# A change to a kernel

A Trainium2 kernel in Tile. Each change is traced through the code before it is run; then its result is given, and at the end why.

## The inputs

From the reference program:

~~~python
kernel_name = 'mk_conv_preact_d4_conv_nhwc96_7db3f0'
~~~

The reference program's inputs, by name, type and shape:

~~~text
x: float32 [8, 48, 48, 96]
L0_conv_in_proj_w: float32 [384, 96]
L0_conv_conv_w: float32 [192, 1, 3, 3]
L0_conv_conv_b: float32 [192]
L0_conv_x_proj_weight: float32 [4, 38, 192]
L0_conv_dt_projs_weight: float32 [4, 192, 6]
L0_conv_dt_projs_bias: float32 [4, 192]
L0_conv_A_logs: float32 [768, 16]
L0_conv_Ds: float32 [768]
L0_conv_out_norm_w: float32 [192]
L0_conv_out_norm_b: float32 [192]
L0_conv_out_proj_w: float32 [96, 192]
L1_conv_W1: float32 [384, 96]
L1_conv_b1: float32 [384]
L1_conv_W2: float32 [96, 384]
L1_conv_b2: float32 [96]
L1_conv_coef: float32 [384, 3]
L2_conv_in_w: float32 [4, 96, 384]
L2_conv_conv_w: float32 [4, 192, 4]
L2_conv_conv_b: float32 [4, 192]
L2_conv_xproj_w: float32 [4, 192, 38]
L2_conv_dt_w: float32 [4, 6, 192]
L2_conv_dt_b: float32 [4, 192]
L2_conv_A_log: float32 [4, 192, 16]
L2_conv_Dp: float32 [4, 192]
L2_conv_outp_w: float32 [4, 192, 96]
L2_conv_out_w: float32 [384, 96]
L2_conv_out_b: float32 [96]
L3_conv_in_proj_w: float32 [384, 96]
L3_conv_conv_w: float32 [192, 1, 3, 3]
L3_conv_conv_b: float32 [192]
L3_conv_x_proj_w: float32 [4, 38, 192]
L3_conv_dt_projs_w: float32 [4, 192, 6]
L3_conv_dt_projs_b: float32 [4, 192]
L3_conv_A_logs: float32 [768, 16]
L3_conv_Ds: float32 [768]
L3_conv_ln_g: float32 [192]
L3_conv_ln_b: float32 [192]
L3_conv_out_proj_w: float32 [96, 192]
~~~

## The kernel

This version passes the check below. Parts that the changes do not touch are left out, as marked.

~~~python
from contextlib import ExitStack
import numpy as np
import concourse.bass as bass
import concourse.tile as tile
from concourse import mybir
from concourse._compat import with_exitstack
F32 = mybir.dt.float32
AF = mybir.ActivationFunctionType
ALU = mybir.AluOpType
PSUM = bass.MemoryType.PSUM
DRAM = bass.MemoryType.DRAM
H, W, C = 48, 48, 96
L = H * W
DH = 96
NS = 16
NK = 4
R = 6
NBC = 2 * NS + R
P = 128
SEG = 48
BLKS = [(0, 10), (10, 10), (20, 10), (30, 10), (40, 8)]
BMAX = 480
WMAX = BMAX + 1
NG = 8
ORDER = [(0, sg) for sg in range(4)] + [(1, sg) for sg in range(3, -1, -1)]
LOAD_BC = (2, 3, 6, 7)
LOAD_DD = (3, 4)
NBUF = 6
UP = 96
UG = 73
UR = 7
NM = 3
FAR = 1e30
CH = 96
ON_POOL = {1: 1, 3: 2, 5: 1, 7: 2}
DIRS_SS = [(False, False), (True, False), (False, True), (True, True)]
DIRS_L2 = [(False, False), (False, True), (True, False), (True, True)]
def seq(t, col):
    if len(t.shape) == 2:
        return t.rearrange("p (h w) -> p w h" if col else "p (h w) -> p h w", w=W)
    return t.rearrange("p a (h w) -> p a w h" if col else "p a (h w) -> p a h w", w=W)
def rows(t, n):
    return t[:, :n].rearrange("p (r s) -> p r s", s=SEG)
class Block:
    def __init__(self, job, k, blk, first, last, rev):
        self.job, self.k, self.blk, self.first, self.last, self.rev = job, k, blk, first, last, rev
        self.r0, self.nr = BLKS[blk]
        self.n = self.nr * SEG
    def columns(self, restart):
        self.m = self.n + (0 if restart else 1)
        self.col = None if restart else self.n if self.rev else 0
        at = 0 if restart or self.rev else 1
        self.at = slice(at, at + self.n)
@with_exitstack
def vss_stack_kernel(ctx: ExitStack, tc: tile.TileContext, i: dict, out: bass.AP):
# ... lines 56 to 58 left out
    const = ctx.enter_context(tc.tile_pool(name="const", bufs=1))
    dram = ctx.enter_context(tc.tile_pool(name="dram", bufs=1, space=DRAM))
    small = ctx.enter_context(tc.tile_pool(name="small", bufs=1))
    def images(name):
        return [dram.tile([C, L], F32, tag=f"{name}{b}", name=f"{name}{b}") for b in range(nb)]
    x1, x2, x3 = images("x1"), images("x2"), images("x3")
    def weights(pool, names):
        w = {}
        for name in names:
            shape = list(i[name].shape)
            w[name] = pool.tile(shape, F32, tag=f"w_{name}", name=f"w_{name}")
            nc.sync.dma_start(w[name], i[name])
        return w
    wc = weights(const, ("gmat", "ident", "red"))
    eps5 = const.tile([P, 1], F32, tag="eps5", name="eps5")
    nc.gpsimd.memset(eps5, 1e-5)
    ones = const.tile([DH, 1], F32, tag="ones", name="ones")
    nc.gpsimd.memset(ones, 1.0 / (2 * DH))
    mean = const.tile([DH, DH], F32, tag="mean", name="mean")
    nc.gpsimd.memset(mean, 1.0 / (2 * DH))
    def negexp(a):
        nc.scalar.activation(a, a, AF.Exp)
        nc.scalar.mul(a, a, -1.0)
    def broadcast(pool, name):
        n = i[name].shape[1]
        t = pool.tile([DH, n], F32, tag=f"w_{name}", name=f"w_{name}")
        nc.sync.dma_start(t, i[name].to_broadcast([DH, n]))
        return t
    def group_norm(x, into, psum, behind=lambda step: step()):
        got = {}
        yield from norm_scale(x, got, psum, behind)
        for r0, nr in BLKS:
            nc.scalar.activation(into(r0, nr), x[:, r0:r0 + nr, :], AF.Identity, bias=got["shift"], scale=got["rs"])
            yield
    def norm_scale(x, got, psum, behind=lambda step: step()):
        def mean_of(v):
            def run():
                got["p"] = psum()
                nc.tensor.matmul(got["p"][:C, :1], lhsT=wc["gmat"], rhs=v, start=True, stop=True)
            behind(run)
        st = small.tile([C, 6, nc.vector.BN_STATS_DIM], F32, tag="st", name="st")
        for n in range(6):
            nc.vector.bn_stats(st[:, n, :], x[:, 8 * n:8 * n + 8, :])
            if n % 2:
                yield
        mv = small.tile([C, 2], F32, tag="mv", name="mv")
        nc.vector.bn_aggr(mv, st)
        yield
        mean_of(mv[:, 0:1])
        yield
        gm = small.tile([C, 1], F32, tag="gm", name="gm")
        nc.vector.tensor_copy(gm, got["p"][:C, :1])
        dev = small.tile([C, 1], F32, tag="dev", name="dev")
        nc.vector.tensor_sub(dev, mv[:, 0:1], gm)
        nc.vector.tensor_mul(dev, dev, dev)
        nc.vector.tensor_add(dev, dev, mv[:, 1:2])
        for _ in range(7):
            yield
        mean_of(dev)
        yield
        rs = small.tile([C, 1], F32, tag="rs", name="rs", bufs=2)
        nc.scalar.activation(rs, got["p"][:C, :1], AF.Sqrt, bias=eps5[:C])
        yield
        nc.vector.reciprocal(rs, rs)
        shift = small.tile([C, 1], F32, tag="shift", name="shift", bufs=2)
        nc.vector.scalar_tensor_tensor(shift, gm, -1.0, rs, ALU.mult, ALU.mult)
        got["rs"], got["shift"] = rs, shift
        yield
    def scans(dirs, restart, a, pools, ps, stage1, opening, done, side, tail):
# ... lines 128 to 134 left out
        carry = pools["carry"].tile([P, 24], F32, tag="carry", name="carry")
        zero = pools["carry"].tile([P, 6], F32, tag="zero", name="zero")
# ... lines 137 to 140 left out
        def load_dd(b, half):
            t = pools["dd"].tile([P, 3 * 2 * WMAX], F32, tag="dd", name="dd")
            nc.sync.dma_start(t[:, :6 * b.m], b.dd[half].unsqueeze(1).to_broadcast([32, 4, 6 * b.m]))
            b.got[half] = t[:, :6 * b.m].rearrange("p (g t m) -> p g t m", g=3, t=2)
        def load_bc(t):
            b, slot = blocks[t // NG], t % NG
            sg = ORDER[slot][1]
            other = t - slot + NG - 1 - slot
            n = min(free, key=lambda n: free[n])
            free[n] = other
            r = pools["bc"].tile([P, 2 * BMAX], F32, tag=f"bc{n}", name=f"bc{n}")
            rows4 = b.bcd[8 * sg:8 * sg + 8, :].rearrange("(s w) n -> s (w n)", w=2)
            nc.sync.dma_start(r[:, :2 * b.n], rows4.unsqueeze(0).to_broadcast([32, 4, 2 * b.n]))
            bcs[t] = bcs[other] = r[:, :2 * b.n].rearrange("p (w n) -> p w n", w=2)
        def copy_b(t):
            if t >= NG * len(blocks):
                return
            b, slot = blocks[t // NG], t % NG
            if slot == NG // 2:
                bps[t] = bps[t - 1]
                return
            bps[t] = ps("b", 1)
            nc.scalar.copy(bps[t][:, :b.n], bcs[t][:, 0, :b.n])
        def units(tile, b, lo, hi):
            return tile[:, lo * b.m:hi * b.m].rearrange("p (u m) -> p u m", m=b.m)
        def make_dbu(t, engine):
# ... lines 167 to 169 left out
            if t // 2 not in dbus:
                dbus[t // 2] = pools["dbu"].tile([P, 6 * WMAX], F32, tag="dbu", name="dbu")
# ... lines 172 to 179 left out
        def bring(t):
            if t >= nt or restart:
                return
            b, q = turns[t]
            o = units(dbus[t], b, 0, 6)[:, :, b.col]
            nc.scalar.copy(o, zero if b.first else carry[:, 6 * q:6 * q + 6])
        def make_da(t, pair):
            if t >= nt:
                return
            b, q = turns[t]
            da = ps("da", 2, 1024)
            das[t, pair] = da
            for u in (2 * pair, 2 * pair + 1):
                half, sg = ORDER[2 * q + u // 3]
                ci = half * 12 + sg * 3 + u % 3
                at = (u - 2 * pair) * b.m
                nc.scalar.activation(da[:, at:at + b.m], b.got[half][:, u % 3, 0, :], AF.Exp, scale=a[:, b.k, ci:ci + 1])
        def scan(t, pair):
            b, q = turns[t]
            da = das.pop((t, pair))[:, :2 * b.m]
            db = dbus[t][:, 2 * pair * b.m:(2 * pair + 2) * b.m]
            if b.rev:
                da, db = da[:, ::-1], db[:, ::-1]
            nc.vector.tensor_tensor_scan(db, da, db, 0.0, ALU.mult, ALU.add)
        def keep(t, sub):
            b, q = turns[t]
            if b.last or restart:
                return
            last = b.at.start if b.rev else b.at.stop - 1
            nc.scalar.copy(carry[:, 6 * q + 3 * sub:6 * q + 3 * sub + 3], units(dbus[t], b, 3 * sub, 3 * sub + 3)[:, :, last])
        def make_hc(t, sub):
            b, q = turns[t]
            n = b.n
            h = units(dbus[t], b, 3 * sub, 3 * sub + 3)[:, :, b.at]
            nc.gpsimd.tensor_mul(h, h, bcs.pop(2 * t + sub)[:, 1, :n].unsqueeze(1).to_broadcast([P, 3, n]))
        def finish(at):
            while ends:
                b, half = ends.pop()
                for n, step in done(b, half, ys.pop((b, half))):
                    later.setdefault(at + n, []).append(step)
        def reduce(t, sub):
            b, q = turns[t]
            n = b.n
            half, slot = q // 2, 2 * (q % 2) + sub
            if slot == 0:
                ys[b, half] = ps("y", 1)
                lhsT, rhs = opening(b, half)
                nc.tensor.matmul(ys[b, half][:DH, :n], lhsT=lhsT, rhs=rhs, start=True, stop=False)
            y = ys[b, half]
            hc = units(dbus[t], b, 3 * sub, 3 * sub + 3)
            for g in range(3):
                nc.tensor.matmul(y[32 * g:32 * g + 32, :n], lhsT=wc["red"], rhs=hc[:, g, b.at], start=False, stop=(slot == 3))
            if slot == 3:
                ends.append((b, half))
            if sub == 1:
                dbus.pop(t)
        steps = {}
        def plan(b, at):
            b.got = {}
            sources(b, pools)
            for n, step in stage1(b).items():
                steps.setdefault(at + n, []).append(step)
        def run(t):
            for step in steps.pop(t, []):
                step()
        for n, b in enumerate(blocks[:2]):
            plan(b, NG * (n - 2))
        for t in range(-2 * NG, 0):
            run(t)
        for half in range(2):
# ... lines 250 to 252 left out
        for n in range(2):
            copy_b(n)
            make_dbu(n, nc.vector)
            make_dbu(n, nc.gpsimd)
        copy_b(2)
        bring(0)
        make_da(0, 0)
        beside = None
        def aside(at):
            for step in later.pop(at, []):
                step()
            nblk, slot = at // NG + 1, at % NG
            if nblk < len(blocks):
                if slot in LOAD_BC:
                    load_bc(NG * nblk + LOAD_BC.index(slot))
                if slot in LOAD_DD:
                    load_dd(blocks[nblk], LOAD_DD.index(slot))
# ... lines 270 to 316 left out
    def scan_pools(stack):
        def pool(name, bufs, **kw):
            return stack.enter_context(tc.tile_pool(name=name, bufs=bufs, **kw))
        ps = pool("ps", 1, space=PSUM)
        def psum(tag, bufs, n=512):
            return ps.tile([P, n], F32, tag=tag, name=f"ps_{tag}", bufs=bufs)
        pools = {"dd": pool("dd", 3), "bc": pool("bc", 1), "dbu": pool("dbu", 4),
                 "carry": pool("carry", 1), "dds": pool("dds", 1), "bcl": pool("bcl", 1),
                 "dr": pool("dr", 4, space=DRAM)}
        return pools, psum
    def sources(b, pools):
        b.dd = [pools["dr"].tile([32, 6 * b.m], F32, tag=f"dd{half}_{b.n}", name=f"dd{half}") for half in range(2)]
        b.bcd = pools["dr"].tile([2 * NS, b.n], F32, tag=f"bcd_{b.n}", name="bcd")
    def store_dd(b, half):
        nc.sync.dma_start(b.dd[half].rearrange("j (g m) -> g j m", g=3), b.dds[:, half, :2 * b.m])
    def sizes(b, half):
        t = b.dds[:, half]
        return [t[:, n * b.m:(n + 1) * b.m][:, b.at] for n in range(2)]
    def make_du(b, half, u):
        n = b.n
        dt, du = sizes(b, half)
        nc.gpsimd.tensor_mul(rows(du, n), rows(dt, n), u)
        if b.col is None:
            at = SEG - 1 if b.rev else 0
            nc.gpsimd.memset(rows(dt, n)[:, :, at:at + 1], FAR)
        else:
            nc.gpsimd.memset(b.dds[:, half, :2 * b.m].rearrange("p (t m) -> p t m", t=2)[:, :, b.col:b.col + 1], FAR)
    def ss2d(l, xin, xout, b0=0):
        stack = ExitStack()
        pools, ps = scan_pools(stack)
        def pool(name, bufs, **kw):
            return stack.enter_context(tc.tile_pool(name=name, bufs=bufs, **kw))
        wt, big, zp, lnp, xio = pool("wt", 1), pool("big", 3), pool("z", 1), pool("ln", 2), pool("xio", 2)
        zdr = pool("zdr", 3, space=DRAM)
        w = weights(wt, [f"{l}_{n}" for n in ("in", "cb", "xp", "dtb", "a", "d", "nw", "nb", "out")])
        dtw = wt.tile([NBC, NK, 2, DH], F32, tag="dtw", name="dtw")
        nc.sync.dma_start(dtw[2 * NS:], i[f"{l}_dtw"])
        a = w[f"{l}_a"]
        negexp(a)
        dsum = wt.tile([DH, 2], F32, tag="dsum", name="dsum")
        nc.vector.tensor_reduce(dsum, w[f"{l}_d"], mybir.AxisListType.X, ALU.add)
        dskip = wt.tile([DH, 2, DH], F32, tag="dskip", name="dskip")
        for half in range(2):
            nc.scalar.activation(dskip[:, half, :], wc["ident"], AF.Identity, scale=dsum[:, half:half + 1])
        taps = broadcast(wt, f"{l}_cw").rearrange("p (t e) -> p t e", t=9)
        nc.vector.tensor_mul(taps, taps, w[f"{l}_in"][:, :2 * DH].unsqueeze(1).to_broadcast([DH, 9, 2 * DH]))
        wnb = wt.tile([DH, 2, C], F32, tag="wnb", name="wnb")
        for half in range(2):
            nc.scalar.activation(wnb[:, half, :], w[f"{l}_out"][:, half, :], AF.Identity, scale=w[f"{l}_nb"][:, half:half + 1])
        xpad = wt.tile([C, H + 2, W + 2], F32, tag="xpad", name="xpad")
        nc.gpsimd.memset(xpad, 0.0)
        us, yss, zs = {}, {}, {}
        def side_psum():
            return ps("side", 1)
        def front(b):
            x = xpad[:, 1:1 + H, 1:1 + W]
            yield from group_norm(x, lambda r0, nr: xpad[:, 1 + r0:1 + r0 + nr, 1:1 + W], side_psum)
        def load_x(b):
            nc.sync.dma_start(xpad[:, 1:1 + H, 1:1 + W], seq(xin[b], False))
        def conv(b):
            us[b] = big.tile([DH, 2, L], F32, tag="big", name="u")
            zs[b] = zdr.tile([DH, 2, L], F32, tag="z", name="zd")
            for r0, nr in BLKS:
                n = nr * SEG
                for half in range(2):
                    pu = side_psum()
                    for slot in range(7):
                        for tap in ((0,), (1, 2), (3,), (4, 5), (6,), (7, 8), ())[slot]:
                            dy, dx = tap // 3, tap % 3
                            nc.tensor.matmul(pu[:DH, :n], lhsT=taps[:, tap, half * DH:(half + 1) * DH],
                                             rhs=xpad[:, r0 + dy:r0 + dy + nr, dx:dx + W],
                                             start=(tap == 0), stop=(tap == 8))
                        if slot == 6:
                            pz = ps("s1", 1)
                            nc.tensor.matmul(pz[:DH, :n], lhsT=w[f"{l}_in"][:, (2 + half) * DH:(3 + half) * DH],
                                             rhs=xpad[:, 1 + r0:1 + r0 + nr, 1:1 + W], start=True, stop=True)
                        yield
                    s = slice(r0 * W, r0 * W + n)
                    nc.scalar.activation(us[b][:, half, s], pu[:DH, :n], AF.Silu, bias=w[f"{l}_cb"][:, half:half + 1])
                    z = zp.tile([DH, BMAX], F32, tag="z", name="z")
                    nc.scalar.activation(z[:, :n], pz[:DH, :n], AF.Silu)
                    yield
                    nc.sync.dma_start(zs[b][:, half, s], z[:, :n])
        def post(b):
            y = yss[b]
            var = small.tile([CH, L // CH], F32, tag="var", name="var")
            for r0, nr in BLKS:
                n = nr * SEG
                s = slice(r0 * W, r0 * W + n)
                pm = side_psum()
                for half in range(2):
                    nc.tensor.matmul(pm[:DH, :n], lhsT=mean, rhs=y[:, half, s], start=(half == 0), stop=(half == 1))
                yield
                yc = y[:, :, s]
                nc.vector.tensor_sub(yc, yc, pm[:DH, :n].unsqueeze(1).to_broadcast([DH, 2, n]))
                yield
                sq = lnp.tile([DH, 2, BMAX], F32, tag="sq", name="sq", bufs=1)
                nc.scalar.activation(sq[:, :, :n], yc, AF.Square)
                yield
                pv = side_psum()
                for c in range(n // CH):
                    for half in range(2):
                        nc.tensor.matmul(pv[:CH, c:c + 1], lhsT=sq[:, half, c * CH:(c + 1) * CH], rhs=ones,
                                         start=(half == 0), stop=(half == 1))
                yield
                nc.vector.tensor_copy(var[:, r0 * W // CH:(r0 * W + n) // CH], pv[:CH, :n // CH])
                yield
            nc.scalar.activation(var, var, AF.Sqrt, bias=eps5[:CH])
# ... lines 425 to 427 left out
            for r0, nr in BLKS:
                n = nr * SEG
                s = slice(r0 * W, r0 * W + n)
                z = lnp.tile([DH, 2, BMAX], F32, tag="zin", name="zin", bufs=1)
                nc.sync.dma_start(z[:, :, :n], zs[b][:, :, s])
                xi = xio.tile([C, BMAX], F32, tag="xi", name="xi")
# ... lines 434 to 476 left out
        def stage1(b):
            n = b.n
            u = seq(us[b.job], dirs[b.k][0])[:, :, b.r0:b.r0 + b.nr, :]
            got = {}
            def raw(half):
                got["p"] = ps("s1", 1)
                nc.tensor.matmul(got["p"][:DH, :n], lhsT=dtw[2 * NS:, b.k, half, :], rhs=b.bcl[2 * NS:, :n],
                                 start=True, stop=True)
            def biased(half):
                nc.scalar.activation(sizes(b, half)[0], got["p"][:DH, :n], AF.Identity,
                                     bias=w[f"{l}_dtb"][:, b.k, half:half + 1])
            def s0():
                got["p"] = ps("s1", 1)
                for half in range(2):
                    nc.tensor.matmul(got["p"][:NBC, :n], lhsT=w[f"{l}_xp"][:, b.k, half, :], rhs=u[:, half],
                                     start=(half == 0), stop=(half == 1))
            def s1():
                b.bcl = pools["bcl"].tile([NBC, BMAX], F32, tag="bcl", name="bcl")
                nc.scalar.copy(b.bcl[:, :n], got["p"][:NBC, :n])
            def s3():
                nc.sync.dma_start(b.bcd, b.bcl[:2 * NS, :n])
                b.dds = pools["dds"].tile([DH, 2, 2 * WMAX], F32, tag="dds", name="dds")
                biased(0)
            def s5():
                biased(1)
                both = b.dds[:, :, b.at]
                nc.scalar.activation(both, both, AF.Softplus)
            def du(half):
                return lambda: make_du(b, half, u[:, half])
            def store(half):
                return lambda: store_dd(b, half)
            return {0: s0, 1: s1, 2: lambda: raw(0), 3: s3, 4: lambda: raw(1), 5: s5, 6: du(0), 7: du(1),
                    NG + 1: store(0), NG + 2: store(1)}
        def so_far(b, half):
            if b.job not in yss:
                yss[b.job] = big.tile([DH, 2, L], F32, tag="big", name="ysum")
            return seq(yss[b.job][:, half], dirs[b.k][0])[:, b.r0:b.r0 + b.nr, :]
        def opening(b, half):
            if b.k == 0:
                return dskip[:, half, :], us[b.job][:, half, b.r0 * W:b.r0 * W + b.n]
            return wc["ident"], so_far(b, half)
        def done(b, half, y):
            nc.scalar.copy(so_far(b, half), rows(y[:DH], b.n))
            return []
        dirs = DIRS_SS
        load_x(0)
        for _ in front(0):
            pass
        for _ in conv(0):
            pass
        scans(dirs, False, a, pools, ps, stage1, opening, done, side, [])
        for _ in post(nb - 1):
            pass
        stack.close()
    def lines(xin, xout):
        stack = ExitStack()
        pools, ps = scan_pools(stack)
        def pool(name, bufs, **kw):
            return stack.enter_context(tc.tile_pool(name=name, bufs=bufs, **kw))
        wt, xpool, up, gp = pool("wt", 1), pool("x", 2), pool("u", 3), pool("gated", 1)
        w = weights(wt, [f"l2_{n}" for n in ("inz", "cb", "xp", "dtb", "a", "d", "outb")])
        dtw = wt.tile([NBC, NK, 2, DH], F32, tag="dtw", name="dtw")
        nc.sync.dma_start(dtw[2 * NS:], i["l2_dtw"])
        a = w["l2_a"]
        negexp(a)
        taps = broadcast(wt, "l2_cw").rearrange("p (k t e) -> p k t e", k=NK, t=4)
        diag = wt.tile([DH, NK, 2, DH], F32, tag="diag", name="diag")
        wo = wt.tile([DH, NK, 2, C], F32, tag="wo", name="wo")
        wl = {}
        for name in ("l2_outpt", "l2_out", "l2_inu"):
            shape = i[name].shape
            t = pools["dbu"].tile([P, 6 * WMAX], F32, tag="dbu", name="dbu")
            t = t[:shape[0], :int(np.prod(shape[1:]))]
            nc.sync.dma_start(t, i[name].rearrange("p k h c -> p (k h c)" if len(shape) == 4 else "p k c -> p (k c)"))
            wl[name] = t.rearrange("p (k h c) -> p k h c" if len(shape) == 4 else "p (k c) -> p k c",
                                   **dict(zip("kh", shape[1:-1])))
        for k in range(NK):
            nc.vector.tensor_mul(taps[:, k], taps[:, k], wl["l2_inu"][:, k].unsqueeze(1).to_broadcast([DH, 4, 2 * DH]))
            for half in range(2):
                nc.scalar.activation(diag[:, k, half, :], wc["ident"], AF.Identity, scale=w["l2_d"][:, k, half:half + 1])
                p = ps("s1", 2)
                nc.tensor.matmul(p[:DH, :C], lhsT=wl["l2_outpt"][:, k, half, :], rhs=wl["l2_out"][:, k, :],
                                 start=True, stop=True)
                nc.scalar.copy(wo[:, k, half, :], p[:DH, :C])
        pad, step = 3, W + 3
        xpads = []
        for n in range(2):
            t = wt.tile([C, (H + 2 * pad) * step + 2 * pad], F32, tag=f"xpad{n}", name=f"xpad{n}")
            nc.gpsimd.memset(t, 0.0)
            xpads.append(t)
        xs = {}
        def shift(t, dy, dx):
            at = (pad + dy) * step + pad + dx
            return t[:, at:at + H * step].rearrange("p (h w) -> p h w", w=step)[:, :, :W]
        def load_x(b):
            xs[b] = xpool.tile([C, L], F32, tag="x", name="x")
            nc.sync.dma_start(xs[b], xin[b])
        def front(b, behind=lambda step: step()):
            xp = xpads[b % 2]
            yield from group_norm(seq(xs[b], False), lambda r0, nr: shift(xp, 0, 0)[:, r0:r0 + nr, :], lambda: ps("s1", 2),
                                  behind)
        def stage1(b):
            n = b.n
            col, rev = dirs[b.k]
            xp = xpads[b.job % 2]
            got = {}
            def shifted(off):
                v = shift(xp, off, 0).rearrange("p h w -> p w h") if col else shift(xp, 0, off)
                return v[:, b.r0:b.r0 + b.nr, :]
            def conv(half):
                def run():
                    got["u", half] = ps("s1", 2)
                    for tap in range(4):
                        off = tap - 3 if not rev else 3 - tap
                        nc.tensor.matmul(got["u", half][:DH, :n], lhsT=taps[:, b.k, tap, half * DH:(half + 1) * DH],
                                         rhs=shifted(off), start=(tap == 0), stop=(tap == 3))
                return run
            def s2():
                b.ub = up.tile([DH, 2, BMAX], F32, tag="ub", name="ub")
                for half in range(2):
                    nc.scalar.activation(b.ub[:, half, :n], got["u", half][:DH, :n], AF.Silu,
                                         bias=w["l2_cb"][:, b.k, half:half + 1])
            def s3():
                got["p"] = ps("s1", 2)
                for half in range(2):
                    nc.tensor.matmul(got["p"][:NBC, :n], lhsT=w["l2_xp"][:, b.k, half, :], rhs=b.ub[:, half, :n],
                                     start=(half == 0), stop=(half == 1))
            def s4():
                b.bcl = pools["bcl"].tile([NBC, BMAX], F32, tag="bcl", name="bcl")
                nc.scalar.copy(b.bcl[:, :n], got["p"][:NBC, :n])
            def s5():
                s4()
                for half in range(2):
                    got[half] = ps("s1", 2)
                    nc.tensor.matmul(got[half][:DH, :n], lhsT=dtw[2 * NS:, b.k, half, :], rhs=b.bcl[2 * NS:, :n],
                                     start=True, stop=True)
            def s6():
                nc.sync.dma_start(b.bcd, b.bcl[:2 * NS, :n])
                b.dds = pools["dds"].tile([DH, 2, 2 * WMAX], F32, tag="dds", name="dds")
                for half in range(2):
                    nc.scalar.activation(sizes(b, half)[0], got[half][:DH, :n], AF.Softplus,
                                         bias=w["l2_dtb"][:, b.k, half:half + 1])
            def s7():
                for half in range(2):
                    got["z", half] = ps("s1", 2)
                    nc.tensor.matmul(got["z", half][:DH, :n], lhsT=w["l2_inz"][:, b.k, half * DH:(half + 1) * DH],
                                     rhs=shifted(0), start=True, stop=True)
                make_du(b, 0, rows(b.ub[:, 0], n))
            def s8():
                b.zb = up.tile([DH, 2, BMAX], F32, tag="zb", name="zb")
                for half in range(2):
                    nc.scalar.activation(b.zb[:, half, :n], got["z", half][:DH, :n], AF.Silu)
                make_du(b, 1, rows(b.ub[:, 1], n))
            def store(half):
                return lambda: store_dd(b, half)
            return {1: conv(0), 2: conv(1), 3: s2, 4: s3, 5: s5, 6: s6, 7: s7, 8: s8,
                    NG + 1: store(0), NG + 2: store(1)}
        def opening(b, half):
            return diag[:, b.k, half, :], b.ub[:, half, :b.n]
        gated, tail = {}, []
        def done(b, half, y):
            n = b.n
            if half == 0:
                gated[b] = gp.tile([DH, 2, BMAX], F32, tag="gated", name="gated")
# ... lines 641 to 644 left out
            def project():
                got["o"] = ps("s1", 2)
                t = gated.pop(b)
                for h in range(2):
                    nc.tensor.matmul(got["o"][:C, :n], lhsT=wo[:, b.k, h, :], rhs=t[:, h, :n], start=(h == 0), stop=(h == 1))
            def add():
                xv = seq(xs[b.job], dirs[b.k][0])[:, b.r0:b.r0 + b.nr, :]
                v = rows(got["o"][:C], n)
                if b.k == 0:
                    nc.vector.scalar_tensor_tensor(xv, v, w["l2_outb"], xv, ALU.add, ALU.add)
                else:
                    nc.vector.tensor_add(xv, xv, v)
                if b.k == NK - 1 and b.last:
                    nc.sync.dma_start(xout[b.job], xs[b.job])
            return [(2, project), (3, add)]
        def side(job):
            if job + 1 < nb:
                for _ in range(NG):
                    yield
                load_x(job + 1)
                for _ in range(3 * NG + 2):
                    yield
                yield from front(job + 1, tail.append)
        dirs = DIRS_L2
        load_x(0)
        for _ in front(0):
# ... lines 671 to 673 left out
    def spectral(xin, xout):
        stack = ExitStack()
        def pool(name, bufs, **kw):
            return stack.enter_context(tc.tile_pool(name=name, bufs=bufs, **kw))
        wt, xpool, xtp, xhp, upp, zp, row, pp, dr = (
            pool("wt", 1), pool("x", 4), pool("xt", 1), pool("xh", 1), pool("up", 2), pool("z", 1), pool("row", 2),
            pool("ps", 1, space=PSUM), pool("dr", 2, space=DRAM))
        def ps(tag, bufs):
            return pp.tile([P, 512], F32, tag=tag, name=f"ps_{tag}", bufs=bufs)
        w = weights(wt, ("l1_w1", "l1_w1h", "l1_b1", "l1_w2", "l1_b2", "l1_coef", "upt", "downt"))
        coef, w2 = w["l1_coef"], w["l1_w2"]
        w2q = wt.tile([P, NM, C], F32, tag="w2q", name="w2q")
        w2l = wt.tile([P, NM, C], F32, tag="w2l", name="w2l")
        c01 = wt.tile([P, NM], F32, tag="c01", name="c01")
# ... lines 688 to 692 left out
        wlin = wt.tile([C, C], F32, tag="wlin", name="wlin")
        p = ps("a", 2)
        for m in range(NM):
            nc.tensor.matmul(p[:C, :C], lhsT=w["l1_w1h"][:, m, :], rhs=w2l[:, m, :], start=(m == 0), stop=(m == NM - 1))
        nc.scalar.copy(wlin, p[:C, :C])
        p = ps("a", 2)
        for m in range(NM):
            nc.tensor.matmul(p[:C, :1], lhsT=w2[:, m, :], rhs=c01[:, m:m + 1], start=(m == 0), stop=(m == NM - 1))
        bias = wt.tile([C, 1], F32, tag="bias", name="bias")
        nc.vector.tensor_add(bias, p[:C, :1], w["l1_b2"])
        bands = [(h0, min(UR, UG - h0)) for h0 in range(0, UG, UR)]
        xs, xts, norms, ups, ydd, wls = {}, {}, {}, {}, {}, {}
        def load(b):
            if b >= nb:
                return
            xs[b] = xpool.tile([C, L], F32, tag="x", name="x")
            nc.sync.dma_start(xs[b], xin[b])
            xts[b] = xtp.tile([H, C, W], F32, tag="xt", name="xt")
            nc.sync.dma_start(xts[b], xin[b].rearrange("c (h w) -> h c w", w=W))
        def heighten(b):
            if b >= nb:
                return
            xh = xhp.tile([UG, W, C], F32, tag="xh", name="xh")
            xt = xts.pop(b)
            for n, c0 in enumerate(range(0, C, 10)):
                ncs = min(10, C - c0)
                pu = ps("a", 2)
                nc.tensor.matmul(pu[:UG, :ncs * W], lhsT=w["upt"], rhs=xt[:, c0:c0 + ncs, :], start=True, stop=True)
                o = xh[:, :, c0:c0 + ncs].rearrange("p w c -> p c w")
                v = rows(pu[:UG], ncs * W)
                if n % 2:
                    nc.scalar.copy(o, v)
                else:
                    nc.vector.tensor_copy(o, v)
                yield
            d = dr.tile([UG, W, C], F32, tag="upd", name="upd")
            nc.sync.dma_start(d, xh)
            ups[b] = upp.tile([W, UG, C], F32, tag="up", name="up")
            nc.sync.dma_start(ups[b], d.rearrange("h w c -> w h c"))
        def norm(b):
            if b >= nb:
                return
            norms[b] = {}
            yield from norm_scale(seq(xs[b], False), norms[b], lambda: ps("a", 2))
            wl = row.tile([C, C], F32, tag="wl", name="wl")
            nc.scalar.activation(wl, wlin, AF.Identity, scale=norms[b]["rs"])
            p = ps("a", 2)
            nc.tensor.matmul(p[:C, :1], lhsT=wlin, rhs=norms[b]["shift"], start=True, stop=True)
            bl = row.tile([C, 1], F32, tag="bl", name="bl")
            nc.vector.tensor_add(bl, bias, p[:C, :1])
            wls[b] = wl, bl
            yield
        def lower(b):
            if b < 0:
                return
            z = zp.tile([UG, W, C], F32, tag="z", name="z")
            nc.sync.dma_start(z, ydd.pop(b).rearrange("w h c -> h w c"))
            yield
            x, (wl, bl) = xs.pop(b), wls.pop(b)
            for w0 in range(0, W, 10):
                nw = min(10, W - w0)
                xv = seq(x, True)[:, w0:w0 + nw, :]
                po = ps("a", 2)
                nc.tensor.matmul(po[:C, :nw * H], lhsT=wl, rhs=xv, start=True, stop=False)
                for j in range(nw):
                    nc.tensor.matmul(po[:C, j * H:(j + 1) * H], lhsT=z[:, w0 + j, :], rhs=w["downt"],
                                     start=False, stop=(j == nw - 1))
                nc.vector.scalar_tensor_tensor(xv, rows(po[:C], nw * H), bl, xv, ALU.add, ALU.add)
                yield
            nc.sync.dma_start(xout[b], x)
        xus, hqs, yms = {}, {}, {}
        def widen(b, n):
            h0, nh = bands[n]
            px = ps("a", 2)
            for j in range(nh):
                nc.tensor.matmul(px[:C, j * UG:(j + 1) * UG], lhsT=ups[b][:, h0 + j, :], rhs=w["upt"], start=True, stop=True)
            xus[n] = row.tile([C, UR * UG], F32, tag="xu", name="xu")
            nc.vector.tensor_scalar(xus[n][:, :nh * UG], px[:C, :nh * UG], norms[b]["rs"], norms[b]["shift"], ALU.mult, ALU.add)
        def hidden(n):
            m7 = bands[n][1] * UG
            hqs[n] = row.tile([P, NM, UR * UG], F32, tag="hq", name="hq")
            xu = xus.pop(n)
            for m in range(NM):
                ph = ps("h", 3)
                nc.tensor.matmul(ph[:, :m7], lhsT=w["l1_w1"][:, m * P:(m + 1) * P], rhs=xu[:, :m7], start=True, stop=True)
                nc.scalar.activation(hqs[n][:, m, :m7], ph[:, :m7], AF.Square, bias=w["l1_b1"][:, m:m + 1])
        def narrow(n):
            nh = bands[n][1]
            hq = hqs.pop(n)
            yms[n] = row.tile([UG, UR * C], F32, tag="ym", name="ym")
            for part, j0 in enumerate(range(0, nh, 4)):
                j1 = min(nh, j0 + 4)
                py = ps("y", 3)
                for j in range(j0, j1):
                    for m in range(NM):
                        nc.tensor.matmul(py[:UG, (j - j0) * C:(j - j0 + 1) * C], lhsT=hq[:, m, j * UG:(j + 1) * UG],
                                         rhs=w2q[:, m, :], start=(m == 0), stop=(m == NM - 1))
                if part:
                    nc.scalar.copy(yms[n][:, j0 * C:j1 * C], py[:UG, :(j1 - j0) * C])
                else:
                    nc.vector.tensor_copy(yms[n][:, j0 * C:j1 * C], py[:UG, :(j1 - j0) * C])
        def slim(b, n):
            h0, nh = bands[n]
            ym = yms.pop(n)
            yd = row.tile([W, UR * C], F32, tag="yd", name="yd")
            for part, j0 in enumerate(range(0, nh, 4)):
                j1 = min(nh, j0 + 4)
                pd = ps("y", 3)
                nc.tensor.matmul(pd[:W, :(j1 - j0) * C], lhsT=w["downt"], rhs=ym[:, j0 * C:j1 * C], start=True, stop=True)
                if part:
                    nc.scalar.copy(yd[:, j0 * C:j1 * C], pd[:W, :(j1 - j0) * C])
                else:
                    nc.vector.tensor_copy(yd[:, j0 * C:j1 * C], pd[:W, :(j1 - j0) * C])
            nc.sync.dma_start(ydd[b][:, h0:h0 + nh, :], yd[:, :nh * C].rearrange("p (h c) -> p h c", c=C))
        load(0)
        for g in (heighten(0), norm(0)):
            for _ in g:
                pass
        load(1)
        last = len(bands) - 1
        for b in range(nb):
            ydd[b] = dr.tile([W, UG, C], F32, tag="ydd", name="ydd")
            beside = [lower(b - 1), heighten(b + 1)]
            norming = norm(b + 1)
            for n in range(-1, last + 3):
                if n + 1 <= last:
                    widen(b, n + 1)
                if 0 <= n <= last:
                    hidden(n)
                if 1 <= n <= last + 1:
                    narrow(n - 1)
                if n >= 2:
                    slim(b, n - 2)
                if n >= 0:
                    g = beside[n >= 6]
                    for _ in range(2):
                        next(g, None)
                        next(norming, None)
            for g in (*beside, norming):
                for _ in g:
                    pass
            load(b + 2)
        for _ in lower(nb - 1):
            pass
        stack.close()
# ... lines 838 to 841 left out
def _halves(a):
    a = a.reshape(*a.shape[:-1], 2, DH)
    return np.moveaxis(a, -1, 0)
def _per_chunk(a):
    a = a.reshape(NK, 2, 3, 32, 4, 4)
    return a.transpose(3, 5, 0, 1, 4, 2).reshape(P, NK, 24)
def _bc_first(a):
    bc = a[..., R:].reshape(*a.shape[:-1], 2, NS)
    return np.concatenate([np.moveaxis(bc, -2, -1).reshape(*a.shape[:-1], 2 * NS), a[..., :R]], axis=-1)
def _filters():
    n, m = np.arange(UG, dtype=np.float64), np.arange(H, dtype=np.float64)
    lo = UP // 4
    f = np.arange(-lo, lo + 1)
    wave = np.cos(2 * np.pi * (n[:, None] / UG - 2 * m[None, :] / UP)[..., None] * f)
    up = 2.0 / UP * wave.sum(-1)
    edge = np.where(np.abs(f) == lo, 0.5, 1.0)
    down = 1.0 / UG * (wave * edge).sum(-1)
    return np.float32(up.T), np.float32(down)
def _layouts(v):
    x = v["x"]
# ... lines 862 to 865 left out
    ):
        xp, dtw, dtb, nw, nb = (v[p + n] for n in names)
        d[f"{l}_in"] = v[p + "in_proj_w"].T
        d[f"{l}_cw"] = v[p + "conv_w"].reshape(2 * DH, 9).T.reshape(1, -1)
        d[f"{l}_cb"] = _halves(v[p + "conv_b"])
        d[f"{l}_xp"] = _bc_first(xp.reshape(NK, NBC, 2, DH).transpose(3, 0, 2, 1))
        d[f"{l}_dtw"] = dtw.reshape(NK, 2, DH, R).transpose(3, 0, 1, 2)
        d[f"{l}_dtb"] = _halves(dtb)
        d[f"{l}_a"] = _per_chunk(v[p + "A_logs"])
        d[f"{l}_d"] = _halves(v[p + "Ds"].reshape(NK, 2 * DH)).transpose(0, 2, 1)
        d[f"{l}_nw"] = _halves(nw)
        d[f"{l}_nb"] = _halves(nb)
        d[f"{l}_out"] = v[p + "out_proj_w"].reshape(C, 2, DH).transpose(2, 1, 0)
    p = "L2_conv_"
    d["l2_inu"], d["l2_inz"] = np.split(v[p + "in_w"].transpose(1, 0, 2), 2, axis=-1)
    d["l2_cw"] = v[p + "conv_w"].transpose(0, 2, 1).reshape(1, -1)
    d["l2_cb"] = _halves(v[p + "conv_b"])
    d["l2_xp"] = _bc_first(v[p + "xproj_w"].reshape(NK, 2, DH, NBC).transpose(2, 0, 1, 3))
    d["l2_dtw"] = v[p + "dt_w"].reshape(NK, R, 2, DH).transpose(1, 0, 2, 3)
    d["l2_dtb"] = _halves(v[p + "dt_b"])
    d["l2_a"] = _per_chunk(v[p + "A_log"])
    d["l2_d"] = _halves(v[p + "Dp"])
    d["l2_outpt"] = v[p + "outp_w"].reshape(NK, 2, DH, C).transpose(3, 0, 1, 2)
    d["l2_out"] = v[p + "out_w"].reshape(NK, C, C).transpose(1, 0, 2)
    d["l2_outb"] = v[p + "out_b"].reshape(C, 1)
    p = "L1_conv_"
# ... lines 892 to 894 left out
    d["l1_w2"] = v[p + "W2"].T.reshape(NM, P, C).transpose(1, 0, 2)
    d["l1_b2"] = v[p + "b2"].reshape(C, 1)
    d["l1_coef"] = v[p + "coef"].reshape(NM, P, 3).transpose(1, 0, 2)
    d["upt"], d["downt"] = _filters()
    d["ident"] = np.eye(C, dtype=np.float32)
    d["gmat"] = np.kron(np.eye(32), np.full((3, 3), 1 / 3)).astype(np.float32)
    d["red"] = np.repeat(np.eye(32, dtype=np.float32), 4, axis=0)
    return {k: np.ascontiguousarray(a) for k, a in d.items()}
def kernel(**inputs):
    import concourse.bacc as bacc
    from concourse.bass_utils import run_bass_kernel_spmd
    arrays = {f"in_{k}_dram": a for k, a in _layouts({k: np.asarray(a) for k, a in inputs.items()}).items()}
    nc = bacc.Bacc("TRN2", target_bir_lowering=False, num_devices=1)
    ins = {k[3:-5]: nc.dram_tensor(k, a.shape, mybir.dt.from_np(a.dtype), kind="ExternalInput").ap()
           for k, a in arrays.items()}
    nb = arrays["in_x_dram"].shape[0]
    out = nc.dram_tensor("out_0_dram", (nb, C, L), F32, kind="ExternalOutput").ap()
    with tile.TileContext(nc) as tc:
        vss_stack_kernel(tc, ins, out)
    r = run_bass_kernel_spmd(nc, [arrays], core_ids=[0])
    y = r.results[0]["out_0_dram"]
    return np.ascontiguousarray(y.reshape(nb, C, H, W).transpose(0, 2, 3, 1))
~~~

## The check

Each version is built for the chip and then run in the instruction-level simulator with its race detector on. The run must end, and the outputs must be finite and agree with the reference within bounds. A version can fail by a data race, a semaphore race, a deadlock, NaN or inf, wrong values, a read of memory that it has not written, or a refusal by the build. The simulator fills memory that was never written with NaN and refuses most reads of bytes that still belong to an earlier tile. Tile gives a tile its slot at its first write; tiles of one tag take their slots in the order in which the code first writes them, while other ready work may be reordered; a deadlock over slots is found when the kernel is built. The race detector takes semaphore waits and drains, with what follows from them, as order. Queue order serves between TensorE's matmuls and transposes, except in the row-tile case below; on another engine it does not order a compute instruction's write after an earlier compute instruction's read, whatever the distance. It also counts as data races, when nothing orders them, two engines on one PSUM bank and 32-partition quadrant, reads included; two matmuls from different row tiles of one tiling mode into one bank and quadrant; and two Pool instructions in which different Q7 cores both read or both write the same 16 partitions, the cores being counted from each operand's start partition. A wait on an engine's compute instruction covers its earlier compute instructions. Most reads of SBUF or PSUM bytes last written under another tensor's name are refused, padding included.

## Change 1, to the kernel above

~~~diff
--- before.py
+++ after.py
@@ -29,6 +29,7 @@
 UP = 96
 UG = 73
 UR = 7
+UCUT = (slice(0, 64), slice(64, UG))
 NM = 3
 FAR = 1e30
 CH = 96
@@ -81,8 +82,9 @@
         nc.scalar.mul(a, a, -1.0)
     def broadcast(pool, name):
         n = i[name].shape[1]
-        t = pool.tile([DH, n], F32, tag=f"w_{name}", name=f"w_{name}")
-        nc.sync.dma_start(t, i[name].to_broadcast([DH, n]))
+        t = pool.tile([P, n + P - DH], F32, tag=f"w_{name}", name=f"w_{name}")
+        nc.gpsimd.memset(t, 0.0)
+        nc.sync.dma_start(t[:DH, :n], i[name].to_broadcast([DH, n]))
         return t
     def group_norm(x, into, psum, behind=lambda step: step()):
         got = {}
@@ -228,7 +230,8 @@
             y = ys[b, half]
             hc = units(dbus[t], b, 3 * sub, 3 * sub + 3)
             for g in range(3):
-                nc.tensor.matmul(y[32 * g:32 * g + 32, :n], lhsT=wc["red"], rhs=hc[:, g, b.at], start=False, stop=(slot == 3))
+                nc.tensor.matmul(y[32 * g:32 * g + 32, :n], lhsT=wc["red"][:, :32], rhs=hc[:, g, b.at], start=False, stop=(slot == 3))
+            nc.tensor.matmul(y[DH:, :n], lhsT=wc["red"][:, 32:], rhs=hc[:, 2, b.at], start=(slot == 0), stop=(slot == 3))
             if slot == 3:
                 ends.append((b, half))
             if sub == 1:
@@ -358,21 +361,22 @@
         dskip = wt.tile([DH, 2, DH], F32, tag="dskip", name="dskip")
         for half in range(2):
             nc.scalar.activation(dskip[:, half, :], wc["ident"], AF.Identity, scale=dsum[:, half:half + 1])
-        taps = broadcast(wt, f"{l}_cw").rearrange("p (t e) -> p t e", t=9)
+        flat = broadcast(wt, f"{l}_cw")
+        taps = flat[:DH, :9 * 2 * DH].rearrange("p (t e) -> p t e", t=9)
         nc.vector.tensor_mul(taps, taps, w[f"{l}_in"][:, :2 * DH].unsqueeze(1).to_broadcast([DH, 9, 2 * DH]))
         wnb = wt.tile([DH, 2, C], F32, tag="wnb", name="wnb")
         for half in range(2):
             nc.scalar.activation(wnb[:, half, :], w[f"{l}_out"][:, half, :], AF.Identity, scale=w[f"{l}_nb"][:, half:half + 1])
-        xpad = wt.tile([C, H + 2, W + 2], F32, tag="xpad", name="xpad")
+        xpad = wt.tile([P, H + 2, W + 2], F32, tag="xpad", name="xpad")
         nc.gpsimd.memset(xpad, 0.0)
         us, yss, zs = {}, {}, {}
         def side_psum():
             return ps("side", 1)
         def front(b):
-            x = xpad[:, 1:1 + H, 1:1 + W]
-            yield from group_norm(x, lambda r0, nr: xpad[:, 1 + r0:1 + r0 + nr, 1:1 + W], side_psum)
+            x = xpad[:C, 1:1 + H, 1:1 + W]
+            yield from group_norm(x, lambda r0, nr: xpad[:C, 1 + r0:1 + r0 + nr, 1:1 + W], side_psum)
         def load_x(b):
-            nc.sync.dma_start(xpad[:, 1:1 + H, 1:1 + W], seq(xin[b], False))
+            nc.sync.dma_start(xpad[:C, 1:1 + H, 1:1 + W], seq(xin[b], False))
         def conv(b):
             us[b] = big.tile([DH, 2, L], F32, tag="big", name="u")
             zs[b] = zdr.tile([DH, 2, L], F32, tag="z", name="zd")
@@ -383,13 +387,14 @@
                     for slot in range(7):
                         for tap in ((0,), (1, 2), (3,), (4, 5), (6,), (7, 8), ())[slot]:
                             dy, dx = tap // 3, tap % 3
-                            nc.tensor.matmul(pu[:DH, :n], lhsT=taps[:, tap, half * DH:(half + 1) * DH],
+                            at = (2 * tap + half) * DH
+                            nc.tensor.matmul(pu[:, :n], lhsT=flat[:, at:at + P],
                                              rhs=xpad[:, r0 + dy:r0 + dy + nr, dx:dx + W],
                                              start=(tap == 0), stop=(tap == 8))
                         if slot == 6:
                             pz = ps("s1", 1)
                             nc.tensor.matmul(pz[:DH, :n], lhsT=w[f"{l}_in"][:, (2 + half) * DH:(3 + half) * DH],
-                                             rhs=xpad[:, 1 + r0:1 + r0 + nr, 1:1 + W], start=True, stop=True)
+                                             rhs=xpad[:C, 1 + r0:1 + r0 + nr, 1:1 + W], start=True, stop=True)
                         yield
                     s = slice(r0 * W, r0 * W + n)
                     nc.scalar.activation(us[b][:, half, s], pu[:DH, :n], AF.Silu, bias=w[f"{l}_cb"][:, half:half + 1])
@@ -539,7 +544,8 @@
         nc.sync.dma_start(dtw[2 * NS:], i["l2_dtw"])
         a = w["l2_a"]
         negexp(a)
-        taps = broadcast(wt, "l2_cw").rearrange("p (k t e) -> p k t e", k=NK, t=4)
+        flat = broadcast(wt, "l2_cw")
+        taps = flat[:DH, :NK * 4 * 2 * DH].rearrange("p (k t e) -> p k t e", k=NK, t=4)
         diag = wt.tile([DH, NK, 2, DH], F32, tag="diag", name="diag")
         wo = wt.tile([DH, NK, 2, C], F32, tag="wo", name="wo")
         wl = {}
@@ -561,7 +567,7 @@
         pad, step = 3, W + 3
         xpads = []
         for n in range(2):
-            t = wt.tile([C, (H + 2 * pad) * step + 2 * pad], F32, tag=f"xpad{n}", name=f"xpad{n}")
+            t = wt.tile([P, (H + 2 * pad) * step + 2 * pad], F32, tag=f"xpad{n}", name=f"xpad{n}")
             nc.gpsimd.memset(t, 0.0)
             xpads.append(t)
         xs = {}
@@ -573,7 +579,7 @@
             nc.sync.dma_start(xs[b], xin[b])
         def front(b, behind=lambda step: step()):
             xp = xpads[b % 2]
-            yield from group_norm(seq(xs[b], False), lambda r0, nr: shift(xp, 0, 0)[:, r0:r0 + nr, :], lambda: ps("s1", 2),
+            yield from group_norm(seq(xs[b], False), lambda r0, nr: shift(xp, 0, 0)[:C, r0:r0 + nr, :], lambda: ps("s1", 2),
                                   behind)
         def stage1(b):
             n = b.n
@@ -588,7 +594,8 @@
                     got["u", half] = ps("s1", 2)
                     for tap in range(4):
                         off = tap - 3 if not rev else 3 - tap
-                        nc.tensor.matmul(got["u", half][:DH, :n], lhsT=taps[:, b.k, tap, half * DH:(half + 1) * DH],
+                        at = ((b.k * 4 + tap) * 2 + half) * DH
+                        nc.tensor.matmul(got["u", half][:, :n], lhsT=flat[:, at:at + P],
                                          rhs=shifted(off), start=(tap == 0), stop=(tap == 3))
                 return run
             def s2():
@@ -620,7 +627,7 @@
                 for half in range(2):
                     got["z", half] = ps("s1", 2)
                     nc.tensor.matmul(got["z", half][:DH, :n], lhsT=w["l2_inz"][:, b.k, half * DH:(half + 1) * DH],
-                                     rhs=shifted(0), start=True, stop=True)
+                                     rhs=shifted(0)[:C], start=True, stop=True)
                 make_du(b, 0, rows(b.ub[:, 0], n))
             def s8():
                 b.zb = up.tile([DH, 2, BMAX], F32, tag="zb", name="zb")
@@ -726,7 +733,8 @@
                     nc.vector.tensor_copy(o, v)
                 yield
             d = dr.tile([UG, W, C], F32, tag="upd", name="upd")
-            nc.sync.dma_start(d, xh)
+            for s in UCUT:
+                nc.sync.dma_start(d[s], xh[s])
             ups[b] = upp.tile([W, UG, C], F32, tag="up", name="up")
             nc.sync.dma_start(ups[b], d.rearrange("h w c -> w h c"))
         def norm(b):
@@ -746,8 +754,11 @@
             if b < 0:
                 return
             z = zp.tile([UG, W, C], F32, tag="z", name="z")
-            nc.sync.dma_start(z, ydd.pop(b).rearrange("w h c -> h w c"))
-            yield
+            d = ydd.pop(b).rearrange("w h c -> h w c")
+            for s in UCUT:
+                nc.sync.dma_start(z[s], d[s])
+            for _ in range(12):
+                yield
             x, (wl, bl) = xs.pop(b), wls.pop(b)
             for w0 in range(0, W, 10):
                 nw = min(10, W - w0)
@@ -812,8 +823,7 @@
         last = len(bands) - 1
         for b in range(nb):
             ydd[b] = dr.tile([W, UG, C], F32, tag="ydd", name="ydd")
-            beside = [lower(b - 1), heighten(b + 1)]
-            norming = norm(b + 1)
+            beside = [lower(b - 1), heighten(b + 1), norm(b + 1)]
             for n in range(-1, last + 3):
                 if n + 1 <= last:
                     widen(b, n + 1)
@@ -823,12 +833,9 @@
                     narrow(n - 1)
                 if n >= 2:
                     slim(b, n - 2)
-                if n >= 0:
-                    g = beside[n >= 6]
-                    for _ in range(2):
-                        next(g, None)
-                        next(norming, None)
-            for g in (*beside, norming):
+                for g in beside + beside:
+                    next(g, None)
+            for g in beside:
                 for _ in g:
                     pass
             load(b + 2)
@@ -898,7 +905,7 @@
     d["upt"], d["downt"] = _filters()
     d["ident"] = np.eye(C, dtype=np.float32)
     d["gmat"] = np.kron(np.eye(32), np.full((3, 3), 1 / 3)).astype(np.float32)
-    d["red"] = np.repeat(np.eye(32, dtype=np.float32), 4, axis=0)
+    d["red"] = np.repeat(np.eye(32, 64, dtype=np.float32), 4, axis=0)
     return {k: np.ascontiguousarray(a) for k, a in d.items()}
 def kernel(**inputs):
     import concourse.bacc as bacc
~~~

### Trace

1. Inventory, in diff order.
 - `UCUT`: slices 0:64 and 64:73.
 - `broadcast`: tile is now [128, n+32], Pool memset, then DMA into `[:DH, :n]`.
 - `reduce`: `red[:, :32]`, plus a matmul into `y[DH:, :n]`.
 - `ss2d`: `flat`/`taps` views, `xpad` on 128 partitions, conv with K=128, M=128.
 - `lines`: the same with `flat`, `xpads`, `shifted(0)[:C]`.
 - `spectral`: split DMAs, 12 yields in `lower`, three generators stepped twice per trip from n=-1.
 - `_layouts`: `red` becomes [128, 64].

2. `broadcast`. For `ss2d`, n = 9·192 = 1728, so `flat` has 1760 columns. `at = (2 * tap + half) * DH` peaks at 17·96 = 1632, and 1632+128 = 1760. For `lines`, n = 3072, giving 3104 columns; the largest `at` is 31·96 = 2976, and 2976+128 = 3104. Both fit exactly. Who writes rows 96..127 and the last 32 columns? `nc.gpsimd.memset(t, 0.0)` does, under the same tile. The DMA overwrites part of the memset; both touch one tile, so the tracked write-after-write orders them. The product into `taps` is a view of the same tile, so matmuls reading `flat` follow it.

3. Conv values in `ss2d`. Rows 96..127 of `flat` are zero, and rows 96..127 of `xpad` are zero from `nc.gpsimd.memset(xpad, 0.0)`, since `load_x` and `front` write only `[:C]`. Rows 0..95 of the product are therefore unchanged. Output columns 96..127 take 32 columns of the next tap or half (or the final zeros): finite values in pu rows 96..127. The reader takes `pu[:DH, :n]`. K=128 and M=128 fit the array, and n ≤ 480 floats fit a bank. The z matmul has `w[...in]` on 96 partitions and `xpad[:C]` on 96: equal K.

4. `lines`. `shift` now returns 128 partitions. `front` slices `[:C]` on the output while the input x has 96. Conv uses `shifted(off)` with K=128 against `flat[:, at:at + P]`. Index check: taps flattened (k t e) with e=192 gives (4k+tap)·192 + half·96, equal to `at`. z uses `[:C]` against 96-row `l2_inz`. `wt` has both xpads fully memset. `taps[:, k]` keeps [96, 4, 192] for the multiply. Users of `shift` in the left-out part of `lines` are not visible.

5. `reduce`. `np.eye(32, 64)` repeated four times is [128, 64]: columns 0..31 equal the old `red`, columns 32..63 are zero. `weights` takes its shape from the input. The added matmul has K=128, M=32 and output partitions 96..127. Is that start legal? The Trainium skill's TensorE page allows output starts at 0/32/64/96 as the column tile. Does `start=(slot == 0)` clear the open group? At slot 0 the opening matmul has set bits on quadrants 0..2, and the added one starts on quadrant 3. The Trainium skill's PSUM page gives the zero region as the bank times the quadrants written, and calls groups in different quadrants of one bank independent. So sums in rows 0..95 survive. Slots 1 and 2 add zero; slot 3 stops. All have their stationary operand starting at partition 0, so no two row tiles meet.

6. Neighbours of that matmul. Its rhs is `hc[:, 2, b.at]`, just read by the g=2 matmul, and `dbus.pop(t)` is later. The ScalarE copy in `done` reads `y[:DH]`; a different quadrant of the bank, and same-bank pairs of two engines in one tile are serialized in any case. The `y` slot's release includes the added access. `side`, `aside`, `done` and `make_dbu` are partly left out; nothing in them is relied upon.

7. Space. SBUF tiles reserve their bytes on all partitions, so 96→128 rows cost nothing; growth is 128 bytes for each flat and 128 for `red`. The total cannot be formed.

8. Split DMAs. `d[s]`, `xh[s]`: rows 0..63 and 64..72 cover all 73 rows. The `ups` load reads every row of d, so it depends on both. For z, `d` has shape (h, w, c); the slices match, with 96-float contiguous runs. Descriptors: 64·48/16 = 192 per engine, and 48 per engine for nine rows, far below the 65,535 limit. Both pieces are written before any read of z.

9. Generator schedule. Bands number 11, last = 10, n = -1..12: 14 trips, 28 steps each. Trip n holds steps 2n+3 and 2n+4. `heighten`: chunks at steps 1..10, DMAs at 11. `lower`: DMA at step 1, chunks at 13..17, output DMA at 18. `norm`: mean at step 5, read at 6; second mean at 13, Sqrt at 14; `wl`/`bl` at 16.

10. Does `norm` hold an "a" bank too long (bufs 2)? Steps 5 and 6 both fall in trip n=1; between them come `lower` (idle) and `heighten` (one bank). Steps 13 and 14 are both in trip n=5; between them comes one `lower` chunk, with `heighten` finished. At most two tiles are live, and no widen comes between.

11. Does `wl` with bufs 2 overflow? For b ≥ 1 with b+1 < nb, `wl(b-1)` is still used at `lower` step 17 (n=7), `wl(b)` is live, and `wl(b+1)` is first written at step 16 (n=6). Three are wanted for two slots, and likewise `bl`. So the ScalarE write of `wl(b+1)` waits for the step-17 matmuls, and the `bl(b+1)` add waits for the step-17 `scalar_tensor_tensor`. This was not the case before, when the chunks ended at n=2.

12. Is that a cycle? The step-16 `p` holds an "a" bank until the `bl` add. Next in "a" order are widen band 8's `px`, then step 17's `po`. `px` takes the bank of step 16's `po`, freed by a ready vector instruction. `px` itself is freed by its `tensor_scalar`, which needs `xu`, freed by hidden(6), earlier and independent. Then `po` of step 17 takes that free bank: slots come from a free pool, not by strict rotation, and other ready work may pass the waiting `wl` and `bl` writes. Step 17 needs z, x, `wl(b-1)` and `bl(b-1)`, all ready. It then frees `wl` and `bl`. The chain ends, with one bank to spare. Under strict rotation it would close into a cycle, so this is the tight place.

13. Other rings in `spectral`. `rs`/`shift` bufs 2: `rs(b+1)` at step 14 replaces `rs(b-1)`, whose readers ended in the preceding image. `up` bufs 2: `ups[b+1]` at step 11 replaces `ups[b-1]`, finished. `z`, `xh`, `xt` with one slot: each prior reader comes earlier in the code. `x` bufs 4: b-1, b, b+1 live, and `load(b + 2)` follows the draining. `ydd(b-1)` was completely written by slim before the first step of trip -1; `wls.pop(b-1)` finds its entry at step 13. For b=0 `lower(-1)` returns, and `xts[1]` exists through `load(1)`. For the last image `heighten` and `norm` return at once.

14. Weighing. No value, race or range fault appears. The riskiest access is `wl(b+1)`/`bl(b+1)` taking the slots of `wl(b-1)`/`bl(b-1)` while `p` holds a bank; the second "a" bank, freed by widen's `nc.vector.tensor_scalar(xus[n]...`, closes it. Second is the quadrant-3 start, closed by the quadrant-wise zero region. The forecast is a pass, with a slot deadlock as the main remaining risk.

Verdict before the run: it passes the check (chance of passing: 80 in 100).

### Result

The version deadlocked.

~~~text
DeadlockException: Deadlock detected!
Tile wl_31607 (needed by I-31608, InstActivation from kernel.py::746) is waiting for a slot of tag 'wl' (without tag= or offset=, a tile's tag is its name) of pool 'row' (bufs=2); all of that tag's slots are held by wl_30491, wl_30908.
Tile bl_31611 (needed by I-31612, InstTensorTensor from kernel.py::750) is waiting for a slot of tag 'bl' (without tag= or offset=, a tile's tag is its name) of pool 'row' (bufs=2); all of that tag's slots are held by bl_30495, bl_30912.
Tile ps_y_31663 (needed by I-31664, InstMatmult from kernel.py::812) is waiting for a slot of tag 'y' of pool 'ps' (bufs=3); all of that tag's slots are held by ps_y_31634, ps_y_31648, ps_y_31660.
If the tiles on a line above must be live at the same time, raise bufs= for their tag or give some of them another tag.
  line 919, in kernel: with tile.TileContext(nc) as tc:
~~~

## Trying a fix

`wl_31607` and `bl_31611` are norm(b+1)'s third pair against `bufs=2`: lower(b-1) still has to read the oldest pair in its last chunk. `for _ in range(12):` moved that chunk to step 17, in trip n=7, behind norm's step 16. Step 12 let later work pass the wait, but the third line shows it did not. Trip 7 writes `ps_y_31634` and `ps_y_31648` in narrow(6), then `ps_y_31660` and waiting `ps_y_31663` in slim(5). Their Vector and Scalar copies come behind the blocked `bl` add and `wl` activation, and step 17's matmuls come behind slim's. The cycle closes before "a" matters. With this schedule `bl` needs a third slot, and `wl` gets one too; more `y` banks would leave step 17's `scalar_tensor_tensor` behind the `bl` add.

~~~diff
--- before.py
+++ after.py
@@ -743,9 +743,9 @@
             norms[b] = {}
             yield from norm_scale(seq(xs[b], False), norms[b], lambda: ps("a", 2))
-            wl = row.tile([C, C], F32, tag="wl", name="wl")
+            wl = row.tile([C, C], F32, tag="wl", name="wl", bufs=3)
             nc.scalar.activation(wl, wlin, AF.Identity, scale=norms[b]["rs"])
             p = ps("a", 2)
             nc.tensor.matmul(p[:C, :1], lhsT=wlin, rhs=norms[b]["shift"], start=True, stop=True)
-            bl = row.tile([C, 1], F32, tag="bl", name="bl")
+            bl = row.tile([C, 1], F32, tag="bl", name="bl", bufs=3)
             nc.vector.tensor_add(bl, bias, p[:C, :1])
             wls[b] = wl, bl
~~~

With three slots, `wl(b+1)` and `bl(b+1)` replace the pair of b-2, whose readers all precede this image in the code, so neither write waits on later work. The price is 384 bytes for `wl` and a small padded slot for `bl` per partition; the large printed spectral tiles come to about 175,000 bytes, which leaves room. The remaining risk is a second fault hidden in the convolution or reduction edits, or in left-out lines; a pass is likely. Chance of passing: 88 in 100.

The patched version passed the check.

The run confirms that a third slot for `wl` and `bl` ends the deadlock. The two tags were not raised separately, and the patched version was not run on a chip. The patch cures the fault for the check, with the schedule of the change kept, and gives up only a little space. By the code, 11 yields instead of 12 would also serve: the last chunk of `lower` would fall in step 16, where `lower` is stepped before `norm` (not run).

## Why change 1 failed

The deciding rule is borne out by the message: later work on an engine did not pass an instruction waiting for a slot. Why none was reordered past it is not printed. It takes three or more images. Before the change, the last chunk of `lower` came at n = 2 and `norm` reached `wl` at n = 7, so the older pair was already free.

On a chip. The build stops while the instructions are being ordered, so no program exists and nothing reaches a chip.

The trace in hindsight. Step 12 went wrong. Step 11 had found the third `wl` and `bl` and the right steps, 16 and 17. Step 12 then closed the question with "The chain ends, with one bank to spare", assuming that ready work would pass the blocked writes.

It followed only tag `a` and left out tag `y`, where `narrow` and `slim` want four tiles from three slots between the two steps.

The spare bank was also false under in-order issue. `p` waits for the `bl` add, and `px` for `nc.vector.tensor_scalar(xus[n]...`, which comes after that add on VectorE. So tag `a` would have stopped step 17 as well (not run). "Under strict rotation it would close into a cycle" named slot rotation, while engine order was the matter.

Step 14 repeats the false closure. Writing out trip n = 7 per engine, with `py = ps("y", 3)` and `pd = ps("y", 3)`, would have shown the circle. The step counts in step 9 hold on recount.

To carry over. When a change puts the last reader of a rotating tile behind the first write of a later one, by delaying the reader or by bringing the write forward, count the live tiles against `bufs`; if they exceed it and the engines issue in the written order, as here, list per engine everything written from that blocked write to the freeing reader, the reader included, and check whether the reader itself, as here the `scalar_tensor_tensor` behind the `bl` add on VectorE, or any data or slot release that it or the work before it on its engine needs, directly or through other engines, sits behind the blocked write.
